# A change to a kernel

A Trainium2 kernel in raw Bass. Each change is traced through the code before it is run; then its result is given, and at the end why.

## The inputs

The reference program's inputs, by name, type and shape:

~~~text
x: float32 [4, 512, 512]
ctx_2048: float32 [4, 512, 512]
mask_Bx1xS2_ff0: float32 [4, 1, 512]
L0_attn_W_in: float32 [512, 1536]
L0_attn_b_in: float32 [1536]
L0_attn_W_out: float32 [512, 512]
L0_attn_b_out: float32 [512]
L0_attn_gamma: float32 [512]
L0_attn_beta: float32 [512]
L0_ffn_W_q: float32 [512, 128]
L0_ffn_keys: float32 [2, 64, 64]
L0_ffn_down_embed: float32 [1024, 512]
L0_ffn_up_embed: float32 [1024, 512]
L0_ffn_gate_w: float32 [512, 2048]
L0_ffn_up_w: float32 [512, 2048]
L0_ffn_down_w: float32 [2048, 512]
~~~

## The kernel

This version passes the check below. Parts that the changes do not touch are left out, as marked.

~~~python
from contextlib import ExitStack
import numpy as np
import concourse.bass as bass
from concourse import mybir
F32 = mybir.dt.float32
F32R = mybir.dt.float32r
BF16 = mybir.dt.bfloat16
I32 = mybir.dt.int32
U32 = mybir.dt.uint32
ALU = mybir.AluOpType
ACT = mybir.ActivationFunctionType
AX = mybir.AxisListType
P = 128
B, S, D = 4, 512, 512
KC = D // P
CHUNKS = (D + D // 2) // P
NT = B * S // P
# ... lines 18 to 23 left out
NE, NK, TOPK, DQ = 1024, 64, 8, 64
# ... lines 25 to 33 left out
C_ID, C_MIX, C_IOTA, C_TRIG = 0, P, 4 * P, 4 * P + TOPK
C_ALL = C_TRIG + TB * 3 * P
def shape_constants():
    c = np.zeros((P, C_ALL), np.float32)
    c[:, C_ID:C_ID + P] = np.eye(P)
# ... lines 39 to 47 left out
    for t in range(TB):
        pos = (256 * (t // 2) + 2 * np.arange(P) + t % 2).astype(np.float32)
        angle = 2.0 * (pos[:, None] * inv_freq[None, :]).astype(np.float64)
        trig[:, t, 0:P] = np.cos(angle)
        trig[:, t, P:3 * P] = np.repeat(np.sin(angle), 2, axis=1) * np.tile(sign, 2)
    return c
class Steps:
    def __init__(self, eng, sem):
        self.eng, self.sem, self.base, self.n = eng, sem, 0, 0
    def did(self, instruction):
        instruction.then_inc(self.sem, 1)
        self.n += 1
        return self.n
    def wait(self, n=None):
        self.eng.wait_ge(self.sem, self.base + (self.n if n is None else n))
def decoder_layer(nc, x, ctx, mask, w_in, b_in, w_out, b_out, gamma, beta, w_q, keys, down_embed, up_embed,
                  gate_w, up_w, down_w, consts, out):
    x2_dram = nc.dram_tensor("x2_dram", (P, NT * D), F32, kind="Internal").ap()
    table_dram = nc.dram_tensor("table_dram", (NE, 2 * D), F32, kind="Internal").ap()
# ... lines 67 to 73 stand in the diff
    up_v = up_w.rearrange("(c p) f -> p c f", p=P)
    down_v = down_w.rearrange("(g c p) n -> p g c n", c=GC, p=P)
    with ExitStack() as whole:
        def sem(name):
            return whole.enter_context(nc.semaphore(name))
        def keep(name, shape, dt):
            return whole.enter_context(nc.sbuf_tensor(name, shape, dt))
        gu = [whole.enter_context(nc.psum_tensor(f"gu{i}", [P, 512], F32)) for i in range(4)]
        ob = [whole.enter_context(nc.psum_tensor(f"ob{i}", [P, 512], F32)) for i in range(4)]
        xall = keep("xall", [P, NT * D], F32)
        ctx_q = keep("ctx_q", [P, B * KC * D], BF16)
        ident = keep("ident", [P, P], F32)
        iota8 = keep("iota8", [P, TOPK], F32)
        neg_half = keep("neg_half", [P, 8], F32)
        ones_row = keep("ones_row", [1, P], F32)
        stat6 = keep("stat6", [P, TB, 6], F32)
        mv = keep("mv", [P, NT, 2], F32)
        var_eps = keep("var_eps", [P, NT], F32)
        rstd = keep("rstd", [P, NT], F32)
# ... lines 93 to 104 left out
        xhat = keep("xhat", [P, TB, D], F32)
# ... lines 106 to 108 left out
        w_stage = [xhat[:, 2 * i:2 * i + 2].rearrange("p t n -> p (t n)") for i in range(2)]
        w_in_s = [sem("w_in0"), sem("w_in1")]
        whi_done, wlo_done, xm_in = sem("whi_done"), sem("wlo_done"), [sem(f"xm_in{b}") for b in range(B)]
        def add_mask(b):
            nc.gpsimd.wait_ge(x1t_mm, TB * (b + 1))
            nc.gpsimd.dma_start(xall[:, b * TB * D:(b + 1) * TB * D].rearrange("p (t n) -> p t n", t=TB), mask[b, 0].partition_broadcast(P).unsqueeze(1).broadcast_to([P, TB, D]),
                                accum_op=ALU.add).then_inc(xm_in[b], 16)
        s_const, ident_in = sem("s_const"), sem("ident_in")
# ... lines 117 to 122 left out
        with ExitStack() as first:
            def sb(name, shape, dt):
                return first.enter_context(nc.sbuf_tensor(name, shape, dt))
# ... lines 126 to 128 left out
            xn_hi = sb("xn_hi", [P, KC, S], F32R)
            xn_lo = sb("xn_lo", [P, KC, S], F32R)
            xs = sb("xs", [P, 2, S], F32)
            qT = sb("qT", [P, KC, S], F32)
# ... lines 133 to 135 left out
            total = sb("total", [P, D + ROT], F32)
            prod = sb("prod", [P, 2, D + ROT], F32)
            crossed = sb("crossed", [P, ROT], F32)
            junk = sb("junk", [P, D], BF16)
            trig = sb("trig", [P, TB, 3 * P], F32)
            mix = sb("mix", [P, 2, P], F32)
            b_kv = sb("b_kv", [P, 2 * D], F32)
            half_bo = sb("half_bo", [P, D], F32)
            gam = sb("gam", [P, KC], F32)
            bet = sb("bet", [P, KC], F32)
            b_q = sb("b_q", [P, KC], F32)
            norm2 = sb("norm2", [P, 2, 2], F32)
            rnorm = sb("rnorm", [P, 2, 2], F32)
            wgt = sb("wgt", [P, 2, 1], F32)
            ones_col = sb("ones_col", [P, 1], F32)
            rsum = sb("rsum", [P, 8], F32)
            amul = sb("amul", [P, KC], F32)
            warm = sb("warm", [P, 1], F32)
            ones_sq = sb("ones_sq", [P, P], F32)
            on_diag = junk[:].bitcast(F32)[:, 0:P]
            minus_m2 = sb("minus_m2", [P, TB], F32)
            x_in = [sem(f"x_in{b}") for b in range(B)]
            x_half = sem("x_half")
            w_raw = [sem(f"w_raw{c}") for c in range(KC)]
            wq_raw, wo_raw = sem("wq_raw"), sem("wo_raw")
            gb_in, bq_in, bkv_in, hb_in = sem("gb_in"), sem("bq_in"), sem("bkv_in"), sem("hb_in")
            c_in, trig_in = sem("c_in"), sem("trig_in")
            w_hi_done, w_lo_done, wq_hi_done, wq_lo_done, wo_hi_done, wo_lo_done = (
                sem(n) for n in ("w_hi_done", "w_lo_done", "wq_hi_done", "wq_lo_done", "wo_hi_done", "wo_lo_done"))
            half_done, idle_ready = sem("half_done"), sem("idle_ready")
            var_ready, rstd_ready = sem("var_ready"), sem("rstd_ready")
            xhat_done, xt_mm, xs_done, hi_done, lo_done = sem("xhat_done"), sem("xt_mm"), sem("xs_done"), sem("hi_done"), sem("lo_done")
            kv_mm, kv_out, sq_done, wgt_ready, prod_done, asum_mm = (sem(n) for n in ("kv_mm", "kv_out", "sq_done", "wgt_ready", "prod_done", "asum_mm"))
            total_all, total_in, rsum_done, mix_mm, amul_done = sem("total_all"), sem("total_in"), sem("rsum_done"), sem("mix_mm"), sem("amul_done")
            qt_mm, qt_out, yhi_done, ylo_done = sem("qt_mm"), sem("qt_out"), sem("yhi_done"), sem("ylo_done")
            att_mm, xb_in, z_done, var2_ready, rstd2_ready = (sem(n) for n in ("att_mm", "xb_in", "z_done", "var2_ready", "rstd2_ready"))
            c_amax, c_scaled, c_y, c_quant = (sem(n) for n in ("c_amax", "c_scaled", "c_y", "c_quant"))
            amax_t, amax_b = sem("amax_t"), sem("amax_b")
            x1_done, x1_centred, x1_scaled, minus_ready, x1_shifted = (sem(n) for n in ("x1_done", "x1_centred", "x1_scaled", "minus_ready", "x1_shifted"))
            arow_done, scale_done, diag_done = sem("arow_done"), sem("scale_done"), sem("diag_done")
            block = first.enter_context(nc.Block())
            LAST = B - 1
            CTX_ORDER = (B - 1, 0, 1, 2)
            X_PARTS = [(0, 0, 2), (0, 2, 2)] + [(b, 0, TB) for b in range(1, B)]
            def part_of(b):
                return b + 1
            def part_cols(p):
                _, first, count = X_PARTS[p]
                return slice(first * P, (first + count) * P)
            def x_bank(p, c):
                return ob[c] if p < 2 else ob[c % 2]
            def tile(j):
                return xall[:, j * D:(j + 1) * D]
            def w_stage_of(c):
                return stage[c // 2][:, (c % 2) * 2 * D:(c % 2 + 1) * 2 * D]
            LAST_MAXIMA = (0, 1, 3, 2)
            def att_bank(b, i):
                return ob[(2 + i) % TB] if b >= LAST - 1 else ob[2 + i % 2]
            @block.sync
            def _(sp):
                def load_x(b):
# ... lines 197 to 212 stand in the diff
                sp.wait_ge(w_lo_done, 2)
                sp.dma_start(stage[0][:].rearrange("p (c n) -> p c n", c=KC), w_out_v).then_inc(wo_raw, 16)
                sp.wait_ge(w_lo_done, 4)
                load_ctx(0)
                load_x(2)
                load_x(3)
                for b in range(1, B):
                    sp.wait_ge(c_amax, b)
                    load_ctx(b)
                for n in range(1, B - 1):
                    sp.wait_ge(c_quant, n)
                    load_ctx(CTX_ORDER[n])
                sp.wait_ge(xt_mm, KC * len(X_PARTS))
                for s, w_v in enumerate((gate_v, up_v)):
                    sp.dma_start(w_stage[s].rearrange("p (c n) -> p c n", c=KC), w_v[:, :, 0:GF]).then_inc(w_in_s[s], 16)
                sp.wait_ge(c_quant, B - 1)
                load_ctx(CTX_ORDER[B - 1])
            @block.gpsimd
            def _(pool):
# ... lines 232 to 237 left out
                def x_rstd(p):
                    b, first, count = X_PARTS[p]
                    cols = slice(b * TB + first, b * TB + first + count)
                    pool.wait_ge(var_ready, p + 1)
                    nc.gpsimd.tensor_tensor(rstd[:, cols], var_eps[:, cols], neg_half[:, 0:count], ALU.pow).then_inc(rstd_ready, 1)
                def add_bias(b):
                    pool.wait_ge(xhat_done, TB * (b + 1))
                    if b == 0:
                        pool.wait_ge(half_done, 1)
                    nc.gpsimd.dma_start(xall[:, b * TB * D:(b + 1) * TB * D].rearrange("p (t n) -> p t n", t=TB), half_bo[:].unsqueeze(1).broadcast_to([P, TB, D]),
                                        accum_op=ALU.add).then_inc(xb_in, 16)
                def weight(b, i):
# ... lines 250 to 255 left out
                    nc.gpsimd.tensor_tensor(wgt[:, i % 2], rnorm[:, i % 2, 0:1], rnorm[:, i % 2, 1:2], ALU.mult).then_inc(wgt_ready, 1)
                def add_products(b, i):
# ... lines 258 to 260 left out
                    nc.gpsimd.dma_start(total[:], prod[:, i % 2], accum_op=ALU.add).then_inc(total_in, 16)
# ... lines 262 to 278 left out
                        weight(b, 3)
                    add_products(b, 2)
                    if b < LAST:
                        weight(b, 3)
                        add_products(b, 3)
                    add_bias(b)
                def minus_mean2(cols):
                    nc.gpsimd.tensor_scalar(minus_m2[:, cols], mv2[:, cols, 0], -1.0, None, ALU.mult).then_inc(minus_ready, 1)
                def last_z_rstd(cols):
                    nc.gpsimd.tensor_tensor(rstd2[:, cols], var2[:, cols], neg_half[:, cols], ALU.pow).then_inc(rstd2_ready, 1)
                pool.wait_ge(x1_done, TB * (LAST - 1))
                pool.wait_ge(var2_ready, LAST)
                minus_mean2(slice(0, TB))
                last_z_rstd(slice(0, TB))
                add_mask(0)
                for i in range(TB):
                    pool.wait_ge(x1_scaled, i + 1)
                    pool.wait_ge(var2_ready, LAST + i + 1)
                    if i < TB - 1:
                        minus_mean2(slice(i, i + 1))
# ... lines 299 to 306 stand in the diff
                    act.wait_ge(w_raw[c], 16)
                    nc.scalar.activation(w_hi[:, c, D:3 * D], w_stage_of(c), ACT.Copy).then_inc(w_hi_done, 1)
                def high_wq():
                    act.wait_ge(wq_raw, 16)
                    nc.scalar.activation(w_hi[:, :, 0:D], qT[:], ACT.Copy).then_inc(wq_hi_done, 1)
                def high_wo():
                    act.wait_ge(wo_raw, 16)
                    nc.scalar.activation(wo_hi[:].rearrange("p c n -> p (c n)"), stage[0][:], ACT.Copy).then_inc(wo_hi_done, 1)
                def scaled_x(p, c):
                    j = KC * p + c
# ... lines 317 to 322 stand in the diff
                    if X_PARTS[p][0] and c == 0:
                        act.wait_ge(qt_mm, KC * X_PARTS[p][0])
                    nc.scalar.activation(xn_hi[:, c, part_cols(p)], xs[:, c % 2, part_cols(p)], ACT.Copy).then_inc(hi_done, 1)
                def high(p, c):
                    scaled_x(p, c)
                    high_x(p, c)
                def squares(b, i):
                    j = TB * b + i
                    act.wait_ge(kv_out, j + 1)
                    if j >= 2:
                        act.wait_ge(wgt_ready, j - 1)
                    for which in range(2):
                        if j or which:
                            act.wait_ge(sq_done, 2 * j + which)
                        nc.scalar.activation(junk[:], kv[:, i % 2, which], ACT.Square, accum_out=norm2[:, i % 2, which:which + 1]).then_inc(sq_done, 1)
                def copy_sums(b):
                    act.wait_ge(asum_mm, b + 1)
                    if b:
                        act.wait_ge(mix_mm, b)
                    nc.scalar.activation(rsum[:, 0:6], ob[0][:, 0:6], ACT.Copy).then_inc(rsum_done, 1)
                def query(b, c):
# ... lines 344 to 346 left out
                    elif c == 0:
                        act.wait_ge(wq_lo_done, 1)
                        act.wait_ge(bq_in, 16)
                    nc.scalar.activation(qT[:, c], ob[2 + c % 2][:], ACT.Identity, bias=b_q[:, c:c + 1]).then_inc(qt_out, 1)
                def high_y(b, c):
                    act.wait_ge(qt_out, KC * b + c + 1)
                    if c == 0:
                        act.wait_ge(amul_done, b + 1)
                        if b:
                            act.wait_ge(att_mm, TB * b)
                    nc.scalar.activation(y_hi[:, c], qT[:, c], ACT.Copy, scale=amul[:, c:c + 1]).then_inc(yhi_done, 1)
                def ctx_scale(n):
                    act.wait_ge(c_in, 16 * (B + n))
                    if n == 0:
                        act.wait_ge(c_amax, B)
                        act.wait_ge(scale_done, 1)
                        act.wait_ge(wo_lo_done, 1)
                    else:
                        act.wait_ge(c_quant, n)
                    nc.scalar.activation(stage[1][:], stage[1][:], ACT.Copy, scale=scale_c[:, 0:1]).then_inc(c_scaled, 1)
                    act.wait_ge(c_scaled, n + 1)
                    nc.scalar.activation(stage[0][:].bitcast(BF16)[:, 0:KC * D], stage[1][:], ACT.Abs, scale=ROUND_TO_4_BITS).then_inc(c_y, 1)
# ... lines 369 to 375 stand in the diff
                    high(1, c)
                high_wq()
                for b in range(B):
                    squares(b, 0)
                    if b == LAST:
                        ctx_scale(2)
                    squares(b, 1)
                    if b:
                        copy_sums(b - 1)
                    else:
                        high_wo()
                    if b < LAST:
                        squares(b, 2)
                    if b:
                        for c in range(KC):
                            high_y(b - 1, c)
                    if b == LAST:
                        squares(b, 2)
                    if b == 2:
# ... lines 395 to 406 left out
                    high(part_of(b + 1), 2)
                    high(part_of(b + 1), 3)
                    if b == 2:
                        ctx_scale(1)
                def centre_x1(b, i):
                    j = TB * b + i
                    act.wait_ge(minus_ready, 1 + (i + 1 if b == LAST else 0))
                    nc.scalar.activation(tile(j), tile(j), ACT.Identity, bias=minus_m2[:, i:i + 1]).then_inc(x1_centred, 1)
                def scale_x1(b, i):
# ... lines 416 to 421 left out
                    nc.scalar.activation(tile(j), tile(j), ACT.Copy, scale=rstd2[:, i:i + 1]).then_inc(x1_scaled, 1)
# ... lines 423 to 449 left out
            def _(dve):
                own = Steps(dve, s_steps)
                def x_stats(b, tiles):
                    for i in tiles:
                        own.did(nc.vector.bn_stats(stat6[:, i], tile(b * TB + i)))
                def x_variance(p):
                    b, first, count = X_PARTS[p]
                    own.wait()
                    for i in range(first, first + count):
                        own.did(nc.vector.bn_aggr(mv[:, b * TB + i], stat6[:, i]))
                    own.wait()
                    a = b * TB + first
                    nc.vector.tensor_scalar(var_eps[:, a:a + count], mv[:, a:a + count, 1], LN_EPS, None, ALU.add).then_inc(var_ready, 1)
                def next_stats(b):
                    dve.wait_ge(x_in[b], 16)
                    own.wait()
                    x_stats(b, range(TB))
                    x_variance(part_of(b))
                def normalise(p):
                    b, first, count = X_PARTS[p]
                    dve.wait_ge(rstd_ready, p + 1)
                    if b:
# ... lines 472 to 478 stand in the diff
                def low_wq():
                    dve.wait_ge(wq_hi_done, 1)
                    nc.vector.tensor_tensor(w_lo[:, :, 0:D], qT[:], w_hi[:, :, 0:D].bitcast(F32), ALU.subtract).then_inc(wq_lo_done, 1)
                def low_wo():
                    dve.wait_ge(wo_hi_done, 1)
                    nc.vector.tensor_tensor(wo_lo[:].rearrange("p c n -> p (c n)"), stage[0][:], wo_hi[:].rearrange("p c n -> p (c n)").bitcast(F32), ALU.subtract).then_inc(wo_lo_done, 1)
                def low(p, c):
                    cols = part_cols(p)
                    dve.wait_ge(hi_done, KC * p + c + 1)
                    nc.vector.tensor_tensor(xn_lo[:, c, cols], xs[:, c % 2, cols], xn_hi[:, c, cols].bitcast(F32), ALU.subtract).then_inc(lo_done, 1)
                def ctx_amax(b):
                    dve.wait_ge(c_in, 16 * (b + 1))
                    nc.vector.tensor_reduce(amax_c[:, b:b + 1], stage[1][:], AX.X, ALU.max, apply_absolute_value=True).then_inc(c_amax, 1)
                def ctx_quantise(n):
                    b = CTX_ORDER[n]
                    dve.wait_ge(c_y, n + 1)
                    own.did(nc.vector.scalar_tensor_tensor(stage[1][:], stage[0][:].bitcast(BF16)[:, 0:KC * D], ROUND_SUBNORMAL, stage[1][:], ALU.max, ALU.add))
                    own.wait()
                    nc.vector.scalar_tensor_tensor(ctx_q[:, b * KC * D:(b + 1) * KC * D], stage[0][:].bitcast(BF16)[:, 0:KC * D], ROUND_SUBNORMAL, stage[1][:], ALU.max, ALU.subtract).then_inc(c_quant, 1)
                def largest(amax):
                    nc.vector.tensor_reduce(amax1[:, 0:1], amax, AX.X, ALU.max).then_inc(amax_t, 1)
                def scale_row():
# ... lines 501 to 507 left out
                    nc.vector.tensor_scalar(arow[0:1, 0:1], arow[0:1, 2:3], FP8_MAX, None, ALU.mult).then_inc(arow_done, 1)
# ... lines 509 to 511 left out
                def diagonal():
                    dve.wait_ge(amax_t, 2)
                    dve.wait_ge(sq_done, 2 * NT)
                    nc.vector.tensor_scalar(on_diag, ident[:], amax1[:, 0:1], None, ALU.mult).then_inc(diag_done, 1)
                def scale_everywhere():
# ... lines 517 to 523 left out
                    nc.vector.tensor_scalar(scale_x[:, 0:1], scale_x[:, 0:1], FP8_MAX, None, ALU.mult).then_inc(scale_done, 1)
                def add_kv_bias(b, i):
# ... lines 526 to 530 left out
                    nc.vector.tensor_tensor(kv[:, i % 2, 0], gu[2 * (i % 2)][:], b_kv[:, 0:D], ALU.add)
                    nc.vector.tensor_tensor(kv[:, i % 2, 1], gu[2 * (i % 2) + 1][:], b_kv[:, D:2 * D], ALU.add).then_inc(kv_out, 1)
                def products(b, i):
# ... lines 534 to 545 left out
                    own.did(nc.vector.scalar_tensor_tensor(both, k_t, w_t, v_t, ALU.mult, ALU.mult))
                    own.did(nc.vector.scalar_tensor_tensor(sinp.rearrange("p (n t) -> p n t", t=2), k_t[:, 0:ROT].rearrange("p (n t) -> p n t", t=2), w_t,
                                                           v_t[:, 0:ROT].rearrange("p (n t) -> p n t", t=2)[:, :, ::-1], ALU.mult, ALU.mult))
                    own.wait()
                    cos2 = trig[:, i, 0:P].unsqueeze(2).broadcast_to([P, P, 2])
                    own.did(nc.vector.tensor_tensor(rotated.rearrange("p (n t) -> p n t", t=2), both[:, 0:ROT].rearrange("p (n t) -> p n t", t=2), cos2, ALU.mult))
                    own.did(nc.vector.tensor_tensor(sinp, sinp, trig[:, i, P:3 * P], ALU.mult))
                    own.wait()
                    nc.vector.tensor_tensor(rotated, rotated, sinp, ALU.add).then_inc(prod_done, 1)
                def last_total():
                    dve.wait_ge(total_in, 16 * (3 * LAST + 2))
                    dve.wait_ge(prod_done, NT)
                    nc.vector.tensor_tensor(total[:], total[:], prod[:, (TB - 1) % 2], ALU.add).then_inc(total_all, 1)
                def multiplier(b):
                    dve.wait_ge(mix_mm, b + 1)
                    nc.vector.tensor_scalar(amul[:], ob[1][:, 0:KC], 0.5, 0.5, ALU.mult, ALU.add).then_inc(amul_done, 1)
                def low_y(b, c):
# ... lines 563 to 565 left out
                    nc.vector.scalar_tensor_tensor(y_lo[:, c], qT[:, c], amul[:, c:c + 1], y_hi[:, c].bitcast(F32), ALU.mult, ALU.subtract).then_inc(ylo_done, 1)
                def residual(b, i):
# ... lines 568 to 570 left out
                    nc.vector.scalar_tensor_tensor(tile(j), tile(j), 2.0, att_bank(b, i)[:], ALU.mult, ALU.add).then_inc(z_done, 1)
                    dve.wait_ge(z_done, j + 1)
                    own.did(nc.vector.bn_stats(stat6[:, i], tile(j)))
                def variance(tiles):
# ... lines 575 to 579 left out
                    nc.vector.tensor_scalar(var2[:, a:e], mv2[:, a:e, 1], LN_EPS, None, ALU.add).then_inc(var2_ready, 1)
                def largest_x1(j):
                    nc.vector.tensor_reduce(amax_x[:, j:j + 1], tile(j), AX.X, ALU.max, apply_absolute_value=True).then_inc(x1_done, 1)
                def finish_x1(b, i):
                    j = TB * b + i
                    dve.wait_ge(rstd2_ready, b + 1)
                    own.did(nc.vector.tensor_scalar(tile(j), tile(j), mv2[:, i, 0:1], rstd2[:, i:i + 1], ALU.subtract, ALU.mult))
                    own.wait()
                    largest_x1(j)
                def largest_late(i):
                    dve.wait_ge(x1_scaled, i + 1)
                    largest_x1(TB * (LAST - 1) + i)
                def largest_centred(i):
                    dve.wait_ge(x1_centred, TB + i + 1)
                    largest_x1(TB * LAST + i)
                def shift_last():
                    j = TB * LAST + TB - 1
                    nc.vector.tensor_scalar(tile(j), tile(j), mv2[:, TB - 1, 0:1], None, ALU.subtract).then_inc(x1_shifted, 1)
                    dve.wait_ge(x1_shifted, 1)
                    largest_x1(j)
                def low_ffn(s, part):
# ... lines 601 to 611 stand in the diff
                x_variance(1)
                low_w(1)
                low(0, 1)
                normalise(1)
                for c in range(2, KC):
                    low_w(c)
                    low(0, c)
                for c in range(KC):
                    low(1, c)
                dve.wait_ge(bkv_in, 16)
                dve.wait_ge(trig_in, 16)
                for b in range(B):
                    if b == LAST:
                        ctx_quantise(1)
                    add_kv_bias(b, 0)
                    if b == 0:
                        add_kv_bias(b, 1)
                        low_wq()
                        products(b, 0)
# ... lines 631 to 635 left out
                    if b == 0:
                        dve.wait_ge(hb_in, 16)
                        nc.vector.tensor_scalar(half_bo[:], half_bo[:], 0.5, None, ALU.mult).then_inc(half_done, 1)
# ... lines 639 to 725 left out
                own.did(nc.vector.tensor_tensor(amax_x[:, TB * LAST:NT], amax_x[:, TB * LAST:NT], rstd2[:], ALU.mult))
# ... lines 727 to 733 left out
            def _(pe):
                def three(dst, lhs_hi, lhs_lo, rhs_hi, rhs_lo, start, stop):
                    nc.tensor.matmul(dst, lhs_hi, rhs_hi, start=start, stop=False)
                    nc.tensor.matmul(dst, lhs_hi, rhs_lo, start=False, stop=False)
                    return nc.tensor.matmul(dst, lhs_lo, rhs_hi, start=False, stop=stop)
                def gather_largest():
                    pe.wait_ge(amax_t, 1)
                    nc.tensor.transpose(ob[3][0:1, P:2 * P], amax1[:, 0:1], ident[:]).then_inc(amax_b, 1)
# ... lines 742 to 747 left out
                def transposes(p, c):
                    b, first, count = X_PARTS[p]
                    if p == 1:
                        pe.wait_ge(xs_done, c + 1)
                    elif p and c >= 2:
                        pe.wait_ge(xs_done, KC * p + c - 1)
                    elif b >= 2:
                        pe.wait_ge(amul_done, b - 1)
                    for i in range(first, first + count):
                        if c == 0:
                            pe.wait_ge(xhat_done, TB * b + i + 1)
                        last = nc.tensor.transpose(x_bank(p, c)[:, i * P:(i + 1) * P], xhat[:, i, c * P:(c + 1) * P], ident[:])
                    last.then_inc(xt_mm, 1)
                def part_of_tile(b, i):
                    return part_of(b) if b else i // 2
                def key_value_high(b, i, k):
                    j = TB * b + i
                    pe.wait_ge(hi_done, KC * part_of_tile(b, i) + k + 1)
# ... lines 766 to 768 left out
                    for part, w in ((0, w_hi), (1, w_lo)):
                        if b == 0:
                            pe.wait_ge((w_hi_done, w_lo_done)[part], k + 1)
                        for n in range(2):
                            nc.tensor.matmul(gu[2 * (i % 2) + n][:], xn_hi[:, k, cols], w[:, k, (1 + n) * D:(2 + n) * D], start=(k == 0 and part == 0), stop=False)
# ... lines 774 to 801 left out
                def mix_sums(b):
# ... lines 803 to 807 left out
                    nc.tensor.matmul(ob[1][:, 2:4], ident[:], rsum[:, 2:4], start=False, stop=True, skip_group_check=True).then_inc(mix_mm, 1)
                def query(b, c, sums=None, mix_of=None):
# ... lines 810 to 819 left out
                    for k in range(KC):
# ... lines 821 to 824 left out
                        last = three(ob[2 + c % 2][:], w_hi[:, k, c * P:(c + 1) * P], w_lo[:, k, c * P:(c + 1) * P], xn_hi[:, k], xn_lo[:, k], k == 0, k == KC - 1)
# ... lines 826 to 854 left out
                pe.wait_ge(ident_in, 16)
# ... lines 856 to 921 left out
                for i in range(TB):
                    pe.wait_ge(kv_out, NT - 1 + i // 2)
                    for c in range(KC):
                        last = nc.tensor.transpose(gu[i][:, c * P:(c + 1) * P], xall[:, i * D + c * P:i * D + (c + 1) * P], ident[:])
# ... lines 926 to 928 left out
                def keep_running(count):
                    for _ in range(count):
                        nc.tensor.transpose(ob[3][:, 0:P], ident[:], ident[:])
# ... lines 932 to 939 left out
        with ExitStack() as second:
# ... lines 941 to 980 left out
            qT = ctx_f32[:, 0:NT * P]
# ... lines 982 to 1004 left out
            def tile(j):
                return xall[:, bass.ds(j * D, D)]
# ... lines 1007 to 1024 left out
            def _(sp):
# ... lines 1026 to 1036 left out
                def store_x2(b):
                    sp.wait_ge(x2_done, TB * (b + 1))
                    sp.dma_start(x2_dram[:, b * TB * D:(b + 1) * TB * D], xall[:, b * TB * D:(b + 1) * TB * D]).then_inc(x2_out[b], 16)
# ... lines 1040 to 1076 left out
                for b in range(B - 1):
                    for k in range(2):
# ... lines 1079 to 1083 left out
                        sp.dma_start(out_tiles[b, k], xall[:, j * D:(j + 2) * D]).then_inc(stored, 16)
                def store_last(i, count):
                    j = TB * (B - 1) + i
                    sp.dma_start(out_tiles[B - 1, i // 2][:, (i % 2) * D:(i % 2 + count) * D], xall[:, j * D:(j + count) * D]).then_inc(stored, 16)
# ... lines 1088 to 1102 left out
            def _(pool):
                own = Steps(pool, s_psteps)
                own.base, own.n = 0, TB * B
                def low_w(m, g_set, r, slot):
                    pool.wait_ge(whi_done, m + 1)
                    hi, lo = parts(g_set, r)
                    nc.gpsimd.tensor_tensor(flat(lo, r), stage_of(r, slot), flat(hi, r).bitcast(F32), ALU.subtract).then_inc(wlo_done, 1)
                def low_h(n, c):
                    pool.wait_ge(hhi_done, GC * n + c + 1)
                    hi, lo = h_of(n)
                    nc.gpsimd.tensor_tensor(lo[:, c], mid[c][:], hi[:, c].bitcast(F32), ALU.subtract).then_inc(hlo_done, 1)
# ... lines 1114 to 1177 left out
                def late_rstd(k, a, e, cols, parity):
                    pool.wait_ge(squared_late, e)
                    nc.gpsimd.tensor_scalar(var3[:, parity, cols], late_square[:, a:e], 1.0 / D, LN_EPS, ALU.mult, ALU.add).then_inc(pool_late, 1)
                    pool.wait_ge(pool_late, k + 1)
                    nc.gpsimd.tensor_tensor(rstd3[:, parity, cols], var3[:, parity, cols], neg_half[:, cols], ALU.pow).then_inc(rstd_out, 1)
                def late_shifts(k, a, e, cols, parity):
                    pool.wait_ge(rstd_out, B - 1 + k)
                    nc.gpsimd.tensor_tensor(late_shift[:, a:e], late_minus[:, a:e], rstd3[:, parity, cols], ALU.mult).then_inc(shift_done, 1)
# ... lines 1186 to 1195 left out
            def _(act):
# ... lines 1197 to 1207 left out
                def scaled(b, tiles):
                    for i in tiles:
# ... lines 1210 to 1213 left out
                        nc.scalar.activation(y_q[i], gu[x1t_bank(b, i)][:], ACT.Copy, scale=scale_x[:, 0:1]).then_inc(y_scaled, 1)
                        act.wait_ge(y_scaled, j + 1)
                        nc.scalar.activation(m_q[i], y_q[i], ACT.Abs, scale=ROUND_TO_4_BITS).then_inc(y_done, 1)
# ... lines 1217 to 1221 left out
                def deviation(i):
# ... lines 1223 to 1225 left out
                    nc.scalar.activation(junk2[:], tile(i), ACT.Square, bias=z_minus[:, i:i + 1], accum_out=z_square[:, i:i + 1]).then_inc(squared, 1)
# ... lines 1227 to 1239 left out
                def experts(n, s):
                    for pos in range(dots_before(n, s), dots_before(*next_slot(n, s))):
# ... lines 1242 to 1245 left out
                        nc.scalar.activation(coef[:, t % 2, k:k + 1], gates[:, t % 2, k:k + 1], ACT.Copy, scale=prob[:, t, k:k + 1]).then_inc(coef_done, 1)
# ... lines 1247 to 1266 left out
                for b in range(B):
                    act.wait_ge(query_mm, b + 1)
                    nc.scalar.activation(qT[:, b * S:(b + 1) * S].rearrange("p (k m o) -> p k o m", k=2, o=2), gu[b][:].rearrange("p (k o m) -> p k o m", k=2, o=2),
# ... lines 1270 to 1276 left out
                def clear_row(k):
                    nc.scalar.activation(rows[k], neg_half[:, 0:1].broadcast_to([P, 2 * D]), ACT.Copy, scale=0.0).then_inc(rows_clear, 1)
# ... lines 1279 to 1306 left out
                def late_deviation(i):
# ... lines 1308 to 1310 left out
                    nc.scalar.activation(late_junk[:], tile(TB * b + i), ACT.Square, bias=late_minus[:, i:i + 1], accum_out=late_square[:, i:i + 1]).then_inc(squared_late, 1)
                def late_normalise(i):
                    act.wait_ge(shift_done, 1 if i < TB else i - TB + 2)
                    nc.scalar.activation(tile(TB * b + i), tile(TB * b + i), ACT.Identity, bias=late_shift[:, i:i + 1],
                                         scale=rstd3[:, (b + i // TB) % 2, i % TB:i % TB + 1]).then_inc(y_act, 1)
# ... lines 1316 to 1322 left out
            def _(dve):
                own = Steps(dve, s_steps)
                own.base, own.n = 0, first_steps[0]
                def quantise(b, tiles):
                    for i in tiles:
# ... lines 1328 to 1332 left out
                        own.did(nc.vector.scalar_tensor_tensor(y, m, ROUND_SUBNORMAL, y, ALU.max, ALU.add))
                        own.wait()
                        nc.vector.scalar_tensor_tensor(x_q[:, i].rearrange("p c n -> p (c n)"), m, ROUND_SUBNORMAL, y, ALU.max, ALU.subtract).then_inc(q_done, 1)
                def residual(b, tiles):
                    for i in tiles:
# ... lines 1338 to 1340 left out
                        nc.vector.scalar_tensor_tensor(tile(j), ob[i][:], unscale[:], tile(j), ALU.mult, ALU.add).then_inc(z2_done, 1)
                        dve.wait_ge(z2_done, j - TB + 1)
                        own.did(nc.vector.bn_stats(stat6[:, i], tile(j)))
                def variance():
# ... lines 1345 to 1348 left out
                    nc.vector.tensor_scalar(var2[:], mv2[:, :, 1], LN_EPS, None, ALU.add).then_inc(v3_ready, 1)
                def first_residual(i):
                    dve.wait_ge(cross_mm, i + 1)
                    dve.wait_ge(xm_in[0], 16)
                    own.did(nc.vector.scalar_tensor_tensor(tile(i), ob[i][:], unscale[:], tile(i), ALU.mult, ALU.add, accum_out=z_sum[:, i:i + 1]))
                    own.wait()
                    nc.vector.tensor_scalar(z_minus[:, i:i + 1], z_sum[:, i:i + 1], -1.0 / D, None, ALU.mult).then_inc(minus_first, 1)
                def first_variance(k):
                    cols = slice(2 * k, 2 * k + 2)
                    dve.wait_ge(squared, 2 * k + 2)
                    nc.vector.tensor_scalar(var2[:, cols], z_square[:, cols], 1.0 / D, LN_EPS, ALU.mult, ALU.add).then_inc(v3_ready, 1)
                def first_normalise(i):
                    dve.wait_ge(r3_ready, i // 2 + 1)
                    nc.vector.tensor_scalar(tile(i), tile(i), z_minus[:, i:i + 1], rstd2[:, i:i + 1], ALU.add, ALU.mult).then_inc(x2_done, 1)
                def normalise(b):
                    dve.wait_ge(r3_ready, b + 2)
                    for i in range(TB):
                        nc.vector.tensor_scalar(tile(TB * b + i), tile(TB * b + i), mv2[:, i, 0:1], rstd2[:, i:i + 1], ALU.subtract, ALU.mult).then_inc(x2_done, 1)
                def low_x2(b):
                    for i in range(TB):
                        j = TB * b + i
                        dve.wait_ge(h2_done, j + 1)
                        nc.vector.tensor_tensor(x2_lo[:, :, j * P:(j + 1) * P], x2t_bank(b, i)[:].rearrange("p (c t) -> p c t", c=KC), x2_hi[:, :, j * P:(j + 1) * P].bitcast(F32), ALU.subtract).then_inc(l2_done, 1)
                def first_low_w(m, r, slot):
                    dve.wait_ge(whi_done, m + 1)
                    hi, lo = parts(0, r)
                    nc.vector.tensor_tensor(flat(lo, r), stage_of(r, slot), flat(hi, r).bitcast(F32), ALU.subtract).then_inc(wlo_done, 1)
                def middle(n, c):
                    dve.wait_ge(silu_done, GC * n + c + 1)
                    dve.wait_ge(up_mm, GC * n + c + 1)
                    nc.vector.tensor_tensor(mid[c][:], gu[2 * c + 1][:], mid[c][:], ALU.mult).then_inc(mid_done, 1)
                def accumulate(n, tb, first=False, tiles=range(TB)):
# ... lines 1381 to 1384 left out
                    for i in tiles:
                        dve.wait_ge(down_mm, TB * n + i + 1)
                        nc.vector.tensor_tensor(tile(TB * tb + i), ob[i][:], tile(TB * tb + i), ALU.add).then_inc(acc_done, 1)
                def route(g):
# ... lines 1389 to 1397 left out
                    own.did(nc.vector.tensor_tensor(pairs, route8[:, :, 0].unsqueeze(3).broadcast_to([P, TB, TOPK, TOPK]),
                                                    route8[:, :, 1].unsqueeze(2).broadcast_to([P, TB, TOPK, TOPK]), ALU.add))
# ... lines 1400 to 1415 left out
                    for s in range(2):
                        own.did(nc.vector.tensor_tensor(chosen, at_f[:, s].unsqueeze(3).broadcast_to(wide), iota8[:].unsqueeze(1).unsqueeze(1).broadcast_to(wide), ALU.is_equal))
                        own.wait()
                        own.did(nc.vector.tensor_tensor(chosen, chosen, sel_f[:, s].unsqueeze(2).broadcast_to(wide), ALU.mult))
                        own.wait()
                        own.did(nc.vector.tensor_reduce(sel_f[:, 2 + s], chosen, AX.X, ALU.add))
                        own.wait()
                    own.did(nc.vector.scalar_tensor_tensor(pick[:, ts], sel_f[:, 2], float(NK), sel_f[:, 3], ALU.mult, ALU.add))
                    own.did(nc.vector.tensor_tensor(prob[:, ts, 0:TOPK], best[:, ts], best[:, ts, 0:1].broadcast_to([P, TB, TOPK]), ALU.subtract))
# ... lines 1425 to 1428 left out
                def probabilities():
# ... lines 1430 to 1432 left out
                    own.did(nc.vector.tensor_reduce(denom[:], prob[:, :, 0:TOPK], AX.X, ALU.add))
# ... lines 1434 to 1437 left out
                    own.did(nc.vector.tensor_tensor(prob[:, :, 0:TOPK], prob[:, :, 0:TOPK], denom[:].unsqueeze(2).broadcast_to([P, NT, TOPK]), ALU.mult))
                    own.wait()
                    own.did(nc.vector.tensor_tensor(best[:], prob[:, :, 0:TOPK], pick[:], ALU.mult))
                    own.wait()
                    own.did(nc.vector.tensor_tensor(prob[:, :, 0:TOPK], prob[:, :, 0:TOPK], best[:], ALU.subtract))
                    own.wait()
                    own.did(nc.vector.tensor_reduce(prob[:, :, TOPK], prob[:, :, 0:TOPK], AX.X, ALU.add))
                    own.wait()
                    own.did(nc.vector.tensor_copy(prob[:, :, 0:TOPK], best[:]))
                def dot(pos):
# ... lines 1448 to 1458 left out
                    nc.vector.tensor_tensor_reduce(out=junk2[:], in0=x2_tok[par][:], in1=row[:, 0:D], scale=1.0, scalar=0.0, op0=ALU.mult, op1=ALU.add,
                                                   accum_out=dots[:, par, k:k + 1]).then_inc(dot_done, 1)
                def add_expert(pos):
# ... lines 1462 to 1466 left out
                    nc.vector.scalar_tensor_tensor(tile(t), row[:, D:2 * D], coef[:, t % 2, k:k + 1], tile(t), ALU.mult, ALU.add).then_inc(pick_done, 1)
# ... lines 1468 to 1475 left out
                own.did(nc.vector.tensor_tensor(unscale[:], scale_x[:, 1:2], scale_c[:, 1:2], ALU.mult))
                own.wait()
                own.did(nc.vector.tensor_scalar(unscale[:], unscale[:], 1.0 / FP8_MAX, 1.0 / FP8_MAX, ALU.mult, ALU.mult))
# ... lines 1479 to 1522 left out
                def add_down(unit, i):
                    dve.wait_ge(down_mm, TB * unit + i + 1)
                    j = TB * (unit % TB) + i
                    nc.vector.tensor_tensor(tile(j), ob[i][:], tile(j), ALU.add).then_inc(acc_done, 1)
# ... lines 1527 to 1529 left out
                def add_with_sum(i):
# ... lines 1531 to 1533 left out
                    nc.vector.scalar_tensor_tensor(tile(j), ob[i % TB][:], 1.0, tile(j), ALU.mult, ALU.add, accum_out=late_sum[:, i:i + 1]).then_inc(acc_done, 1)
                    dve.wait_ge(acc_done, n + 1)
                    nc.vector.tensor_scalar(late_minus[:, i:i + 1], late_sum[:, i:i + 1], -1.0 / D, None, ALU.mult).then_inc(minus_done, 1)
                def early_normalise(i):
                    dve.wait_ge(rstd_out, B - 1)
                    j = TB * (B - 2) + i
                    nc.vector.tensor_scalar(tile(j), tile(j), late_minus[:, i:i + 1], rstd3[:, (B - 2) % 2, i:i + 1], ALU.add, ALU.mult).then_inc(y_out, 1)
                def final_variance(b):
# ... lines 1542 to 1545 left out
                    nc.vector.tensor_scalar(var3[:, b % 2], mv3[:, b % 2, :, 1], LN_EPS, None, ALU.add).then_inc(var_out, 1)
                def final_normalise(b):
                    dve.wait_ge(rstd_out, b + 1)
                    for i in range(TB):
                        nc.vector.tensor_scalar(tile(TB * b + i), tile(TB * b + i), mv3[:, b % 2, i, 0:1], rstd3[:, b % 2, i:i + 1], ALU.subtract, ALU.mult).then_inc(y_out, 1)
# ... lines 1551 to 1571 left out
                def last_variance(tiles):
# ... lines 1573 to 1577 left out
                    nc.vector.tensor_scalar(var3[:, (B - 1) % 2, a:e], mv3[:, (B - 1) % 2, a:e, 1], LN_EPS, None, ALU.add).then_inc(var_out, 1)
                def last_normalise(i):
                    j = TB * (B - 1) + i
                    dve.wait_ge(rstd_out, B + 3)
                    nc.vector.tensor_scalar(tile(j), tile(j), mv3[:, (B - 1) % 2, i, 0:1], rstd3[:, (B - 1) % 2, i:i + 1], ALU.subtract, ALU.mult).then_inc(y_out, 1)
# ... lines 1583 to 1594 left out
            def _(pe):
                def three(dst, lhs, rhs, start, stop):
                    nc.tensor.matmul(dst, lhs[0], rhs[0], start=start, stop=False)
                    nc.tensor.matmul(dst, lhs[0], rhs[1], start=False, stop=False)
                    return nc.tensor.matmul(dst, lhs[1], rhs[0], start=False, stop=stop)
                def x2_transposes(b, free):
                    for i in range(TB):
                        free(i)
                        pe.wait_ge(x2_done, TB * b + i + 1)
                        for c in range(KC):
                            j = TB * b + i
                            last = nc.tensor.transpose(x2t_bank(b, i)[:, c * P:(c + 1) * P], xall[:, j * D + c * P:j * D + (c + 1) * P], ident[:])
                        last.then_inc(x2t_mm, 1)
                def transposes(b, tiles, bank, count, free):
                    for i in tiles:
                        free(i)
                        for c in range(KC):
                            j = TB * b + i
                            last = nc.tensor.transpose(gu[bank(i)][:, c * P:(c + 1) * P], xall[:, j * D + c * P:j * D + (c + 1) * P], ident[:])
                        last.then_inc(count, 1)
# ... lines 1615 to 1682 left out
                def freed(count, base):
                    return lambda i: pe.wait_ge(count, base + i + 1)
# ... lines 1685 to 1701 left out
                def keep_running(bank, count):
                    for _ in range(count):
                        nc.tensor.transpose(bank[:, 0:P], ident[:], ident[:])
# ... lines 1705 to 1739 left out
                for b in range(B):
                    pe.wait_ge(mid_done, 3 * GC + b // 2 + 1)
                    for k in range(2):
                        for s in range(2):
                            at = s * (NT * P // 2) + (2 * b + k) * P
                            last = nc.tensor.matmul(gu[b][:, (2 * k + s) * P:(2 * k + s + 1) * P], qT[:, at:at + P], key_sb[:, s].rearrange("p h n -> p (h n)"),
# ... lines 1746 to 1777 left out
~~~

## The check

Each version is built for the chip and then run in the instruction-level simulator with its race detector on. The run must end, and the outputs must be finite and agree with the reference within bounds. A version can fail by a data race, a semaphore race, a deadlock, NaN or inf, wrong values, a read of memory that it has not written, or a refusal by the build. The simulator fills memory that was never written with NaN and refuses most reads of bytes that still belong to an earlier tile.

## Change 1, to the kernel above

~~~diff
--- before.py
+++ after.py
@@ -67,7 +67,7 @@
     x_tiles = x.rearrange("b s d -> (b s) d").rearrange("(b k p h) d -> b p k (h d)", b=B, k=2, p=P)
     out_tiles = out.rearrange("b s d -> (b s) d").rearrange("(b k p h) d -> b k p (h d)", b=B, k=2, p=P)
     ctx_v = ctx.rearrange("b (c p) n -> p b c n", p=P)
-    w_in_v = w_in.rearrange("(c p) n -> c p n", p=P)
+    w_in_v = w_in.rearrange("(p c) n -> c p n", c=KC)
     w_out_v = w_out.rearrange("(c p) n -> p c n", p=P)
     w_q_v = w_q.rearrange("(c p) n -> p c n", p=P)
     gate_v = gate_w.rearrange("(c p) f -> p c f", p=P)
@@ -197,16 +197,16 @@
                     sp.dma_start(xall[:, b * TB * D:(b + 1) * TB * D].rearrange("p (k n) -> p k n", k=2), x_tiles[b]).then_inc(x_in[b], 16)
                 def load_ctx(b):
                     sp.dma_start(stage[1][:].rearrange("p (c n) -> p c n", c=KC), ctx_v[:, b]).then_inc(c_in, 16)
-                sp.dma_start(xall[:, 0:2 * D], x_tiles[0][:, 0]).then_inc(x_half, 16)
-                sp.dma_start(ident[:], consts[:, C_ID:C_ID + P]).then_inc(ident_in, 16)
+                sp.dma_start(xall[:, 0:D], x_tiles[0][:, 0, 0:D]).then_inc(x_half, 16)
                 for c in range(KC):
                     sp.dma_start(w_stage_of(c), w_in_v[c][:, D:3 * D]).then_inc(w_raw[c], 16)
                     if c == 0:
                         sp.dma_start(xall[:, 2 * D:4 * D], x_tiles[0][:, 1]).then_inc(x_in[0], 16)
                 sp.dma_start(b_kv[:], b_in[D:3 * D].partition_broadcast(P)).then_inc(bkv_in, 16)
                 sp.dma_start(trig[:].rearrange("p a b -> p (a b)"), consts[:, C_TRIG:C_TRIG + TB * 3 * P]).then_inc(trig_in, 16)
-                sp.dma_start(qT[:], w_in.rearrange("(c p) n -> p c n", p=P)[:, :, 0:D]).then_inc(wq_raw, 16)
+                sp.dma_start(qT[:], w_in.rearrange("(p c) n -> p c n", c=KC)[:, :, 0:D]).then_inc(wq_raw, 16)
                 load_x(1)
+                sp.dma_start(b_q[:], b_in[0:D].rearrange("(c p) -> p c", p=P), allow_slow_non_contiguous=True).then_inc(bq_in, 16)
                 sp.dma_start(half_bo[:], b_out.partition_broadcast(P)).then_inc(hb_in, 16)
                 sp.dma_start(mix[:].rearrange("p a b -> p (a b)"), consts[:, C_MIX:C_MIX + 2 * P]).then_inc(s_const, 16)
                 sp.dma_start(iota8[:], consts[:, C_IOTA:C_IOTA + TOPK]).then_inc(s_const, 16)
@@ -299,8 +299,10 @@
                     last_z_rstd(slice(i, i + 1))
             @block.scalar
             def _(act):
-                for dst, src, count in ((gam, gamma, gb_in), (bet, beta, gb_in), (b_q, b_in[0:D], bq_in)):
-                    act.dma_start(dst[:], src.rearrange("(c p) -> p c", p=P), allow_slow_non_contiguous=True).then_inc(count, 16)
+                act.dma_start(xall[:, D:2 * D], x_tiles[0][:, 0, D:2 * D]).then_inc(x_half, 16)
+                act.dma_start(ident[:], consts[:, C_ID:C_ID + P]).then_inc(ident_in, 16)
+                for dst, src in ((gam, gamma), (bet, beta)):
+                    act.dma_start(dst[:], src.rearrange("(p c) -> p c", c=KC)).then_inc(gb_in, 16)
                 act.wait_ge(s_pool_const, 1)
                 nc.scalar.activation(warm[:], neg_half[:, 0:1], ACT.Copy)
                 def high_w(c):
@@ -317,6 +319,7 @@
                     act.wait_ge(xt_mm, j + 1)
                     if j >= 2:
                         act.wait_ge(lo_done, j - 1)
+                    act.wait_ge(xs_done, j)
                     nc.scalar.activation(xs[:, c % 2, part_cols(p)], x_bank(p, c)[:, part_cols(p)], ACT.Identity, scale=gam[:, c:c + 1], bias=bet[:, c:c + 1]).then_inc(xs_done, 1)
                 def high_x(p, c):
                     act.wait_ge(xs_done, KC * p + c + 1)
@@ -369,7 +372,11 @@
                 high_w(0)
                 act.wait_ge(gb_in, 32)
                 for c in range(KC):
-                    high(0, c)
+                    if c == 0:
+                        act.wait_ge(xt_mm, 1)
+                        nc.scalar.activation(xn_hi[:, 0, part_cols(0)], x_bank(0, 0)[:, part_cols(0)], ACT.Identity, scale=gam[:, 0:1], bias=bet[:, 0:1]).then_inc(hi_done, 1)
+                    else:
+                        high(0, c)
                     if c + 1 < KC:
                         high_w(c + 1)
                 for c in range(KC):
@@ -472,7 +479,8 @@
                         dve.wait_ge(xt_mm, KC * p)
                     for i in range(first, first + count):
                         j = TB * b + i
-                        nc.vector.tensor_scalar(xhat[:, i], tile(j), mv[:, j, 0:1], rstd[:, j:j + 1], ALU.subtract, ALU.mult).then_inc(xhat_done, 1)
+                        nc.vector.tensor_scalar(xhat[:, i].rearrange("p (c q) -> p c q", c=KC), tile(j).rearrange("p (q c) -> p c q", c=KC), mv[:, j, 0:1], rstd[:, j:j + 1],
+                                                ALU.subtract, ALU.mult).then_inc(xhat_done, 1)
                 def low_w(c):
                     dve.wait_ge(w_hi_done, c + 1)
                     nc.vector.tensor_tensor(w_lo[:, c, D:3 * D], w_stage_of(c), w_hi[:, c, D:3 * D].bitcast(F32), ALU.subtract).then_inc(w_lo_done, 1)
@@ -601,11 +609,16 @@
                     dve.wait_ge(whi_done, s + 1)
                     nc.vector.tensor_tensor(part[1], w_stage[s].rearrange("p (c n) -> p c n", c=KC), part[0].bitcast(F32), ALU.subtract).then_inc(wlo_done, 1)
                 nc.vector.memset(kv[:, 1, 1], 0.0).then_inc(idle_ready, 1)
-                dve.wait_ge(x_half, 16)
-                x_stats(0, (0, 1))
+                for i in range(2):
+                    dve.wait_ge(x_half, 16 * (i + 1))
+                    x_stats(0, (i,))
                 x_variance(0)
                 normalise(0)
+                dve.wait_ge(gb_in, 32)
+                dve.wait_ge(xt_mm, 1)
+                nc.vector.tensor_scalar(xs[:, 0, part_cols(0)], x_bank(0, 0)[:, part_cols(0)], gam[:, 0:1], bet[:, 0:1], ALU.mult, ALU.add).then_inc(xs_done, 1)
                 low_w(0)
+                dve.wait_ge(xs_done, 1)
                 low(0, 0)
                 dve.wait_ge(x_in[0], 16)
                 x_stats(0, (2, 3))
~~~

### Trace

**Step 1. The hunks, in order.**
- `w_in_v` becomes `"(p c) n -> c p n"`: chunk c, partition p holds row 4p+c instead of 128c+p.
- Sync queue: the x half-load shrinks to `xall[:, 0:D]`, still `x_half` +16. The `ident` load leaves, the `qT` weight view changes as above, and the `b_q` load arrives with its old view.
- Scalar queue: it loads `xall[:, D:2 * D]` with `x_half` +16, then `ident`, then `gam` and `bet` with view `"(p c) -> p c"`.
- `scaled_x`: `act.wait_ge(xs_done, j)` is added.
- Part 0, chunk 0: ACT writes `xn_hi` straight from `x_bank(0, 0)`, with `hi_done` +1.
- `normalise`: output viewed `(c q)`, input viewed `(q c)`.
- DVE start: per-tile waits on `x_half`, then a DVE write of `xs[:, 0]` from the same bank, with `xs_done` +1.

**Step 2. Is the feature permutation consistent?** `xhat[:, i]` position (c, q) takes tile element 4q+c. The transpose of columns `c * P:(c + 1) * P` puts feature 4q+c on partition q. `gam[q, c]` is gamma[4q+c], and `w_hi[q, c]` holds row 4q+c through both `w_in_v` and the `qT` view. The contraction over (partition, chunk) therefore pairs equal features. `b_q` and `w_out_v` index output features of the projection, which were not permuted, and both keep `(c p)`. The residual reads `tile(j)`, not `xhat`. The values agree.

**Step 3. Are the new access patterns legal?** In `normalise` both sides are [128, 4, 128]. The input steps 4 elements inside a partition and dim 0 remains the partition, as the Trainium skill's SBUF page requires. `gam[:]` is [128, 4] from 16-byte runs. `x_tiles[0][:, 0, 0:D]` is [128, 512]. The DVE `tensor_scalar` has one PSUM input and two fp32 `[P, 1]` scalars in SBUF. Nothing is out of bounds.

**Step 4. What can meet the first `x_half` wait?** The producers are:
`sp.dma_start(xall[:, 0:D], x_tiles[0][:, 0, 0:D]).then_inc(x_half, 16)` and
`act.dma_start(xall[:, D:2 * D], x_tiles[0][:, 0, D:2 * D]).then_inc(x_half, 16)`.
The consumer is `for i in range(2): dve.wait_ge(x_half, 16 * (i + 1)); x_stats(0, (i,))`.

At i = 0 the wait is for 16, followed by `bn_stats` on `tile(0)`, columns 0:512. At i = 1 the wait is for 32, which needs both transfers.

The question is whether 16 implies that tile 0 has landed. The ACT DMA is the first instruction of ACT's program and has no wait before it. Sync's first DMA likewise has no printed wait against ACT. Both are in flight together on two queues. ACT's transfer alone can bring the count to 16 with tile 1 landed and tile 0 not. A mixture such as 9 + 7 also reaches 16. The Trainium skill's DMA page states that nothing orders DMAs across the 16 engines, and warns of exactly this case: with two DMAs in flight on one semaphore, a wait can be filled by the other's early completions.

No other wait stands between this one and `bn_stats`; the instruction before it on DVE is the `kv` memset. So the wait for 16 can be met by different increments, and the read of `tile(0)` is not ordered behind its own write. The old code had one DMA per 16, so it had no such ambiguity. This hazard is followed to the end: nothing closes it.

**Step 5. `gb_in`, `ident_in`, `bq_in`.** `gb_in` takes two DMAs, but both waits are for 32, the full total, so neither order matters. `ident_in` has one producer and the PE wait of 16. `bq_in` has one producer and the wait in `query`. These close.

**Step 6. `xs_done` now has two engines incrementing.** DVE makes the first increment. ACT's next is at j = 1, after `act.wait_ge(xs_done, 1)`, so ACT cannot count before DVE. At j = 4 the wait is for 4, at the last j it is for all earlier ones. `hi_done` remains ACT only. That count closes.

**Step 7. Is there a PSUM conflict on `ob[0]`?** `x_bank(0, 0)` is `ob[0]`, columns 0:256. ACT reads it after `xt_mm` ≥ 1 and `gb_in` ≥ 32. DVE reads the same bytes after the same two values. Neither waits for the other: ACT's `hi_done` follows its read, and DVE first asks for `hi_done` in `low(0, 0)`, after its own read. ACT also has `high_w(0)` before it, which only shifts timing.

The PSUM page counts two engines reading one bank and quadrant at once as a collision, reads against reads included. This is a second hazard. Whether the detector counts two reads is not shown by the printed lines.

**Step 8. Does PE write `ob[0]` under ACT's read?** `transposes(1, 0)` waits for `xs_done` ≥ 1, now DVE's read only. It also waits for `xhat_done` ≥ 3, which `normalise(1)` raises. On DVE that comes after `low(0, 0)`, which waited for `hi_done` ≥ 1, ACT's read. So this write is ordered.

**Step 9. Slot reuse and deadlock.** `xs` slot 0 is rewritten at j = 2 after `lo_done` ≥ 1, which is `low(0, 0)`. `low(0, 0)` itself waits for `xs_done` ≥ 1, covering DVE's own write. For a cycle: DVE's new step needs `xt_mm` 1, which needs `xhat_done` 2 and `ident_in`; `low_w(0)` needs `high_w(0)`, which ACT issues earlier. ACT at j = 1 needs `xs_done` 1, available before DVE blocks on `low_w(0)`. No cycle appears.

**Step 10. Weighing.** The arithmetic holds and no deadlock shows. Two hazards remain. The `x_half` wait for 16, with two unordered DMAs on different queues, is met first, at DVE's first statistics, and is ambiguous by construction on every schedule. The `ob[0]` double read comes later. The forecast is a failure reported as a semaphore race on `x_half`, with an unordered read of `tile(0)` as its other face.

Verdict before the run: it fails with a semaphore race (chance of passing: 7 in 100).

### Result

The version failed with a semaphore race.

~~~text
SemaphoreRace: DVE (I-643) waits for semaphore $119 x_half >= 16, which can be met by SP (I-52) (incremented it to 16) and also by Activation (I-248) (incremented it to 32): on hardware the wait may pass after either.
~~~

## Trying a fix

Step 4 found this fault: the message's DVE wait (I-643) for `x_half` >= 16 can be met by SP's increment (I-52, to 16) or Activation's (I-248, to 32). A repair must count each half separately, so that Activation's load keeps its own queue without waiting for SP's.

~~~diff
--- before.py
+++ after.py
@@ -156,5 +156,5 @@
             minus_m2 = sb("minus_m2", [P, TB], F32)
             x_in = [sem(f"x_in{b}") for b in range(B)]
-            x_half = sem("x_half")
+            x_half, x_half1 = sem("x_half"), sem("x_half1")
             w_raw = [sem(f"w_raw{c}") for c in range(KC)]
             wq_raw, wo_raw = sem("wq_raw"), sem("wo_raw")
@@ -300,5 +300,5 @@
             @block.scalar
             def _(act):
-                act.dma_start(xall[:, D:2 * D], x_tiles[0][:, 0, D:2 * D]).then_inc(x_half, 16)
+                act.dma_start(xall[:, D:2 * D], x_tiles[0][:, 0, D:2 * D]).then_inc(x_half1, 16)
                 act.dma_start(ident[:], consts[:, C_ID:C_ID + P]).then_inc(ident_in, 16)
                 for dst, src in ((gam, gamma), (bet, beta)):
@@ -611,5 +611,5 @@
                 nc.vector.memset(kv[:, 1, 1], 0.0).then_inc(idle_ready, 1)
                 for i in range(2):
-                    dve.wait_ge(x_half, 16 * (i + 1))
+                    dve.wait_ge((x_half, x_half1)[i], 16)
                     x_stats(0, (i,))
                 x_variance(0)
~~~

Each semaphore now has one producer and a wait for its full 16, so tile 0 is read behind SP's load and tile 1 behind Activation's. One more semaphore is used; with `x_half` at number 119 and likely about sixty named after it in this scope, 256 should suffice. The unordered reads of `ob[0]` from step 7 remain: two reads are unlikely to be reported as a data race, but they are the main risk here. A pass is likely. Chance of passing: 88 in 100.

The patched version failed with a data race.

~~~text
PsumBankConflict: PSUM bank conflict (core 0): DVE READ(ob0) and the earlier Activation READ(ob0) both use PSUM bank 4, partitions 0-31, and nothing orders them: the earlier instruction is Activation instruction #7 and engine DVE is only synchronized with Activation instructions through #0. Two engines may not access one 2048-byte PSUM bank within the same 32-partition quadrant at the same time, reads included and whether or not their bytes overlap (here partitions 0-127 on Activation and 0-127 on DVE): the bank is one single-ported RAM per partition and the hardware does not arbitrate. On trn2 the NEFF runs to completion and NRT reports TRAINIUM_NC_ERROR_TYPE_PSUM_COLLISION (NRT_EXEC_COMPLETED_WITH_ERR, code 1004), a colliding read can return corrupted data and a colliding Activation or DVE write is mostly dropped; measured for every pairing of a PE write, an Activation read or write and a DVE read or write in one block, clean across quadrants and across banks. Order the two with a semaphore wait, or put them on different banks. (neuron-cc's scheduler fences such pairs, in a pass co
~~~

### A second try, on top of the first

The race on `x_half` is no longer reported; the hazard that step 7 left open now shows. After `xt_mm` reaches 1, ACT reads `x_bank(0, 0)`, which is `ob[0]`, into `xn_hi`, and the change's new DVE `tensor_scalar` reads the same columns into `xs`. DVE waits only for `gb_in` and `xt_mm`, and first asks for `hi_done` in `low(0, 0)`, after its read. The message says DVE is synchronized with Activation only through #0, while ACT's read is #7; its end is cut. Here one read can wait for the other. ACT's read already raises `hi_done`, which nothing else raises before it, so a DVE wait for 1 in front of its read supplies the order without a new semaphore. The reverse order would hold `xn_hi`, which the matmuls need, behind DVE.

~~~diff
--- before.py
+++ after.py
@@ -617,4 +617,5 @@
                 dve.wait_ge(gb_in, 32)
                 dve.wait_ge(xt_mm, 1)
+                dve.wait_ge(hi_done, 1)
                 nc.vector.tensor_scalar(xs[:, 0, part_cols(0)], x_bank(0, 0)[:, part_cols(0)], gam[:, 0:1], bet[:, 0:1], ALU.mult, ALU.add).then_inc(xs_done, 1)
                 low_w(0)
~~~

ACT's first `hi_done` needs `w_raw[0]`, `gb_in` and `xt_mm`, none of which waits for DVE's read, so no cycle forms; ACT's wait for `xs_done` 1 comes later. `transposes(1, 0)` still waits for DVE's `xs_done`, which now also follows ACT's read, so PE's next write to `ob[0]` stays ordered. No count changes. The remaining risk is a conflict in left-out lines, and a pass is likely. Chance of passing: 90 in 100.

The patched version passed the check.

The run confirms both halves of the repair together, in the simulator and not on a chip: each tile's load has its own count, and DVE reads `ob[0]` after ACT. That cures both faults and gives up the overlap of those two reads; DVE's read now also follows `high_w(0)`, for which the next call, `low_w(0)`, waits anyway. Counting each half separately was not the only repair of the first fault: a wait for 32 before both statistics would also have counted both transfers in full. The first try's forecast held two reads "unlikely to be reported"; the detector reports them. `dve.wait_ge(xt_mm, 1)` is now implied by the wait for `hi_done`.

## Why change 1 failed

For a wait for at least a count, an increment that it did not count is safe if it is ordered after the wait or after the increments that were counted. Activation's `x_half` increment was ordered after neither. Before the change, one DMA brought both tiles and was the only printed producer of the 16. A chip would be exposed too: statistics could read stale bytes of tile 0 (not run).

The second fault has its own rule, which the Trainium skill's PSUM page gives: two engines may not use one bank in the same 32-partition quadrant at once, even if both only read. Before the change, ACT alone read `x_bank(0, 0)` for part 0, and DVE took its operands from `xs` and `xn_hi` in SBUF.

The trace in hindsight. The forecast was right: step 4 decided it, on the two `x_half` producers and the wait for 16. Step 6's count of `xs_done` holds. Step 7 found the second fault, but left open whether the detector counts two reads; the first try's run shows that it does. That fault came to light once the semaphore race was gone.

To carry over. When two transfers that can be in flight together share one semaphore, on one queue or on two, check every wait below the full total: here 16 of 32 did not say which tile had landed. When a second engine is given a read in a PSUM bank and 32-partition quadrant that another engine uses, order it against that engine's accesses, reads included.
